# A change to a kernel

A Trainium2 kernel in raw Bass. Each change is traced through the code before it is run; then its result is given, and at the end why.

## The inputs

From the reference program:

~~~python
kernel_name = 'mk_sandwich_d4_jaxref_r8_c25b3a'
~~~

The reference program's inputs, by name, type and shape:

~~~text
L0_attn_x: float32 [1, 2048, 128]
L0_attn_ln1_w: float32 [128]
L0_attn_ln1_b: float32 [128]
L0_attn_ln2_w: float32 [128]
L0_attn_ln2_b: float32 [128]
L0_attn_time_decay: float32 [128]
L0_attn_time_first: float32 [128]
L0_attn_tmk: float32 [128]
L0_attn_tmv: float32 [128]
L0_attn_tmr: float32 [128]
L0_attn_att_kw: float32 [128, 128]
L0_attn_att_vw: float32 [128, 128]
L0_attn_att_rw: float32 [128, 128]
L0_attn_att_ow: float32 [128, 128]
L0_attn_f_tmk: float32 [128]
L0_attn_f_tmr: float32 [128]
L0_attn_f_kw: float32 [512, 128]
L0_attn_f_rw: float32 [128, 128]
L0_attn_f_vw: float32 [128, 512]
L0_ffn_Win: float32 [128, 64]
L0_ffn_bin_: float32 [64]
L0_ffn_W1: float32 [64, 16]
L0_ffn_b1: float32 [64, 16]
L0_ffn_W2: float32 [64, 16]
L0_ffn_b2: float32 [64]
L0_ffn_Wout: float32 [64, 128]
L0_ffn_bout: float32 [128]
L1_attn_wq: float32 [128, 128]
L1_attn_wk: float32 [128, 128]
L1_attn_wv: float32 [128, 128]
L1_attn_wo: float32 [128, 128]
L1_attn_wg1: float32 [128, 8]
L1_attn_wg2: float32 [8, 128]
L1_attn_norm_w: float32 [128]
L1_ffn_k0: bool [256, 512]
L1_ffn_k1: bool [512, 512]
L1_ffn_k2: bool [512, 128]
L1_ffn_s0: float32 []
L1_ffn_s1: float32 []
L1_ffn_s2: float32 []
L2_attn_in_proj_weight: float32 [3072, 128]
L2_attn_in_proj_bias: float32 [3072]
L2_attn_out_proj_weight: float32 [128, 1024]
L2_attn_out_proj_bias: float32 [128]
L2_ffn_router_w: float32 [64, 128]
L2_ffn_e_bias: float32 [64]
L2_ffn_Wg: float32 [64, 128, 64]
L2_ffn_Wu: float32 [64, 128, 64]
L2_ffn_Wd: float32 [64, 64, 128]
L2_ffn_SWg: float32 [128, 128]
L2_ffn_SWu: float32 [128, 128]
L2_ffn_SWd: float32 [128, 128]
L3_attn_in_proj_w: float32 [512, 128]
L3_attn_conv_w: float32 [256, 1, 4]
L3_attn_conv_b: float32 [256]
L3_attn_x_proj_w: float32 [32, 256]
L3_attn_dt_proj_w: float32 [256, 256]
L3_attn_dt_proj_b: float32 [256]
L3_attn_A_log: float32 [256, 16]
L3_attn_D_param: float32 [256]
L3_attn_out_proj_w: float32 [128, 256]
L3_ffn_gate_w: float32 [16, 128]
L3_ffn_gate_bias: float32 [16]
L3_ffn_w1: float32 [16, 64, 128]
L3_ffn_w2: float32 [16, 128, 64]
L3_ffn_w3: float32 [16, 64, 128]
L3_ffn_ws1: float32 [64, 128]
L3_ffn_ws2: float32 [128, 64]
L3_ffn_ws3: float32 [64, 128]
~~~

## The kernel

This version passes the check below. Parts that the changes do not touch are left out, as marked.

~~~python
from contextlib import ExitStack, contextmanager
import concourse.bass as bass
import numpy as np
from concourse import mybir
P = 128
T = 2048
N = 512
CHUNKS = T // N
TILES = N // P
PAD = 4
LEAD = 3
F32 = mybir.dt.float32
# ... lines 13 to 19 left out
NORMS = ["pre0", "ln1", "ln2", "post0", "pre1", "post1", "pre2", "rms", "post2", "pre3", "post3",
         "pre4", "post4", "pre5", "post5", "pre6", "post6", "pre7", "post7"]
NORM = {name: i for i, name in enumerate(NORMS)}
# ... lines 23 to 28 left out
LAYOUT = [
    [("kw", 128), ("vw", 128), ("rw", 128), ("ow", 128), ("frw", 128), ("fkw", 512), ("fvw", 512),
     ("vec", 12)],
# ... lines 32 to 52 left out
def cols(c, off=0, n=N):
    return bass.ds(c * N + off, n) if not isinstance(c, int) else slice(c * N + off, c * N + off + n)
class Chain:
# ... lines 56 to 60 left out
    def wait(self, but=0):
        self.eng.wait_ge(self.sem, self.reg + (self.n - but))
    @contextmanager
    def each(self, count, per):
        start, reg = self.n, self.reg
        with self.eng.Fori(0, count) as i:
            self.reg = reg + i * per
            yield i
        assert self.n - start == per, (self.n - start, per)
        self.reg = reg
        self.n = start + count * per
def y_before(layer):
    return CHUNKS * (1 + sum(k not in CENTRED for k in range(layer)))
def hold(eng, sem, value):
    if not isinstance(value, int) or value > 0:
        eng.wait_ge(sem, value)
        if not isinstance(value, int):
            eng.nop(nofuse=True)
def at_least(eng, sem, value):
    if not isinstance(value, int) or value > 0:
        eng.wait_ge(sem, value)
def sandwich(nc, x, out, weights, bools, moe0, moe1, consts, selectors, rope):
    ctx = ExitStack()
    with ctx:
        def sb(name, shape, dt=F32):
            return ctx.enter_context(nc.sbuf_tensor(name, shape, dt))
# ... lines 87 to 93 stand in the diff
            q_bank2 k_bank2 g1_bank g2_bank k2_ready sigq_ready q_used g1_ready gate_ready
            m_ready md_ready me_ready s_ready rs_ready vb_bank vb_used st_ready
            qm_ready qm_used og_ready nrm_ready wo_bank setup2
            f_setup a1_bank a1_relu a2_bank a2_relu a3_bank
            comb_bank comb_ready
            lg_bank lg_ready sc_bank coef_ready ct_bank ct_ready
            g_bank u_bank sg_ready t_ready hid_ready e_done
            coef_stored coef_loaded0 coef_loaded1
            a_ready xs_bank xs_ready conv_ready xa_ready z_bank z_ready dt_bank dt_ready dl_ready du_ready bc_bank bc_read bcp_ready
            bb_bank cb_bank bs_ready da_ready db_ready hs_done hc_ready sum_done carry_saved
            x_hi_ready x_split gu_hi_ready gu_split d_hi_ready d_split hh_ready hl_ready
            sc_copied qr_ready fx_split a1_split a2_split
            yt_ready yg_ready mo_bank mo_ready sum_ready back_ready""".split()
        s = {n: ctx.enter_context(nc.semaphore(n)) for n in names}
        resid = sb("resid", [P, T])
        mean0 = sb("mean0", [P, T])
        normed = sb("normed", [P, T])
        y = sb("y", [P, T])
        sq = sb("sq", [P, T])
        rstd = sb("rstd", [P, T])
        tmp = sb("tmp", [P, T])
        with nc.sbuf_tensor("g", [P, 13, T + PAD], F32) as g:
            pass
        parts = sb("parts", [P, 13, T + PAD], F32R)
        arena = [sb(f"arena{i}", [P, ARENA[i]]) for i in range(2)]
        kbool_words = arena[1][:, 3100:3100 + 896].bitcast(mybir.dt.uint32)
# ... lines 120 to 122 left out
        neg_ident = sb("neg_ident", [P, P])
        coef_dram = nc.dram_tensor("coef_scratch", (80, T), F32).ap()
        small = sb("small", [P, 64])
        carry = sb("carry", [P, 32])
        ps = ctx.enter_context(nc.psum_tensor("ps", [P, 8, N], F32))
        ident, centring, averaging = (const[:, i * 128:(i + 1) * 128] for i in range(3))
        sel_bc = sel
        def W(layer, name, a=0, b=None):
            lo, hi = AT[layer][name]
            return arena[layer % 2][:, lo + a:(hi if b is None else lo + b)]
        def derived(layer, a, b):
            return arena[layer % 2][:, WIDTH[layer] + a:WIDTH[layer] + b]
        def G(i, c, off=0, n=N):
            return g[:, i, cols(c, off, n)]
        def turned(a, n_experts):
            per_bank = N // n_experts
            at = (a % per_bank) * n_experts
            return ps[:, 4 + a // per_bank, at:at + n_experts]
        def nam_hidden(j):
            return g[:, j // 4, (j % 4) * N:(j % 4 + 1) * N]
        def nam_parts(j):
            return [parts[:, k + j // 4, (j % 4) * N:(j % 4 + 1) * N] for k in (2, 4)]
        def nam_lo_of(j):
            return "nam_lo_dve" if j % 2 == 0 else "nam_lo_pool"
        def two_of(a, b, k):
            return g[:, a if k % 4 < 2 else b, 2 * (k % 2) * N:2 * (k % 2 + 1) * N].rearrange("p (r n) -> p r n", r=2)
        def H(c):
            return normed[:, cols(c)]
        def fast_states(e):
            home = (1, 3, 10, 5)[e // 2]
            return g[:, home, (e % 2) * 2 * N:(e % 2 + 1) * 2 * N].rearrange("p (r n) -> p r n", r=2)
        def fast_decay(c):
            return ps[:, 1 + c, :]
        def v_bank(k):
# ... lines 157 to 162 stand in the diff
        nam_b1, nam_bout = small[:, 0:8], small[:, 8:9]
        scales = small[:, 9:12]
        comb_bias, comb_sum = small[:, 12:13], small[:, 52:53]
        one = small[:, 13:14]
        eps5, eps6 = small[:, 49:50], small[:, 50:51]
        sign0, sign1, sign2 = parts[:, 6, 0:512], parts[:, 7, 0:2048], parts[:, 6, 512:1024]
        hid1 = [parts[:, k, 0:T] for k in (2, 3)]
        hid2 = [parts[:, k, 0:T] for k in (4, 5)]
        comb, comb_t = derived(4, 0, 128), derived(4, 128, 256)
        wo_normed = derived(2, 0, 128)
        wout_centred = derived(6, 0, 256)
        neg_a = small[:, 16:48]
        diag_d = g[:, 12, 1536:1792].rearrange("p (i n) -> p i n", i=2)
        sc_rows = g[:, 0, 0:T]
        coef_rows = g[0:64, 4, 0:T]
        coef_wide = [g[:, 2 + k, 0:T] for k in range(2)]
        bc_rows = g[0:96, 12, 0:1536].bitcast(BF16)
        pair_w = [g[:, 7, i * PAIR:(i + 1) * PAIR] for i in range(2)]
        x_hi, x_lo, hid_hi, hid_lo = (parts[:, k, 0:T] for k in (8, 9, 10, 11))
        w_hi = [parts[:, 12, 2 * i * PAIR:(2 * i + 1) * PAIR] for i in range(2)]
        w_lo = [parts[:, 12, (2 * i + 1) * PAIR:2 * (i + 1) * PAIR] for i in range(2)]
        x_tiles = x.rearrange("(c a p) f -> p c a f", a=TILES, p=P)
        out_tiles = out.rearrange("(c a p) f -> p c a f", a=TILES, p=P)
        x_in = g[:, 11:13, 0:1024]
        carried = carry.rearrange("p (i n) -> p i n", i=2)
        def states(k):
# ... lines 189 to 194 left out
        def _(sp):
# ... lines 196 to 201 left out
            for layer in range(LAYERS):
                if layer >= 2:
                    sp.wait_ge(s["centred"], CHUNKS * (layer + 1))
                sp.dma_start(arena[layer % 2][:, 0:WIDTH[layer]],
                             weights[:, lo:lo + WIDTH[layer]]).then_inc(s["w_loaded"], 16)
                sp.wait_ge(s["w_loaded"], 16 * (layer + 1))
# ... lines 208 to 250 left out
        def _(pe):
            def mm(o, lhsT, rhs, start=True, stop=True, **kw):
                return nc.tensor.matmul(o, lhsT, rhs, start=start, stop=stop, **kw)
# ... lines 254 to 258 left out
                by = "sq_act" if name in ACT_SQUARES else "sq_pool"
                k = (ACT_SQUARES if name in ACT_SQUARES else POOL_SQUARES).index(name)
                for c in range(CHUNKS):
                    pe.wait_ge(s[by], k * CHUNKS + c + 1)
                    mm(ps[:, bank + c, :], matrix, sq[:, cols(c)]).then_inc(s["var_ready"], 1)
            def boundary(layer):
                if layer not in CENTRED:
                    centre(y_before(layer), lambda c: y[:, cols(c)], 0)
                if layer == 3:
                    pe.wait_ge(s["comb_ready"], 2)
                variance(f"post{layer}")
                if layer + 1 < LAYERS:
                    variance(f"pre{layer + 1}")
            def h(layer, c):
                pe.wait_ge(s["h_ready"], layer * CHUNKS + c + 1)
            def three_passes(o, w, x, start=True, stop=True):
                mm(o, w[0], x[0], start, False, skip_group_check=True)
                mm(o, w[0], x[1], False, False, skip_group_check=True)
                return mm(o, w[1], x[0], False, stop, skip_group_check=True)
            pe.wait_ge(s["consts_loaded"], 16)
            for c in range(CHUNKS):
                pe.wait_ge(s["x_loaded"], 16 * CHUNKS)
                for a in range(TILES):
                    last = nc.tensor.transpose(ps[:, c, a * P:(a + 1) * P],
                                               x_in[:, c // 2, (c % 2) * 512 + a * P:(c % 2) * 512 + (a + 1) * P],
                                               ident)
# ... lines 285 to 290 stand in the diff
                return mm(o, last_w[w], G(0, c, 0), False, True)
# ... lines 292 to 311 stand in the diff
            for c in range(CHUNKS):
                pe.wait_ge(s["rw_ready"], c + 1)
                mm(ps[:, c, :], W(0, "ow"), G(4, c)).then_inc(s["ow_bank"], 1)
            for c in range(CHUNKS):
                pe.wait_ge(s["x1_ready"], c + 1)
                mm(ps[:, 4 + c, :], centring, G(5, c)).then_inc(s["centred"], 1)
            variance("ln2", 0)
            for c in range(CHUNKS):
                pe.wait_ge(s["mix_ready"], c + 1)
                mm(ps[:, c, :], W(0, "frw"), G(4, c)).then_inc(s["fr_bank"], 1)
            pe.wait_ge(s["sr2_ready"], CHUNKS)
            for c in range(CHUNKS):
                pe.wait_ge(s["relu_ready"], 4 * c)
                for m in range(4):
                    mm(ps[:, m, :], W(0, "fkw", m * 128, m * 128 + 128), G(2, c)).then_inc(s["fk_bank"], 1)
                for m in range(4):
                    pe.wait_ge(s["kk_ready"], 4 * c + m + 1)
                    last = mm(ps[:, 4 + c, :], W(0, "fvw", m * 128, m * 128 + 128),
                              g[:, 7, m * N:(m + 1) * N], m == 0, m == 3)
                last.then_inc(s["fv_bank"], 1)
            boundary(0)
            pe.wait_ge(s["w_loaded"], 32)
            pe.wait_ge(s["nam_setup"], 1)
            h(1, 3)
            mm(ps[:, 7, 0:1], W(1, "wout")[0:64], W(1, "b2")[0:64]).then_inc(s["nam_bias_bank"], 1)
# ... lines 337 to 346 left out
            pe.wait_ge(s["w_loaded"], 48)
# ... lines 348 to 360 left out
            def spread_v(k):
# ... lines 362 to 364 left out
                mm(ps[:, v_bank(k), :], W(2, "wv", e * 128, e * 128 + 128), H(c)).then_inc(s["vb_bank"], 1)
# ... lines 366 to 385 left out
            pe.wait_ge(s["x_ready"], 4 * CHUNKS)
# ... lines 387 to 399 left out
            for c in range(CHUNKS):
# ... lines 401 to 412 left out
                else:
                    pe.wait_ge(s["w_loaded"], 80)
# ... lines 415 to 436 left out
            def experts(layer, n_experts, pairs, order, r0):
                pe.wait_ge(s["w_loaded"], 16 * (layer + 1))
# ... lines 439 to 442 left out
                pe.wait_ge(s["x_ready"], CHUNKS * (layer + 1))
                for c in range(CHUNKS):
                    pe.wait_ge(s["lg_ready"], CHUNKS * order + c + 1)
                    for a in range(c * TILES, (c + 1) * TILES):
                        last = nc.tensor.transpose(turned(a, n_experts), sc_rows[0:n_experts, a * P:(a + 1) * P],
                                                   ident[0:n_experts, 0:n_experts])
# ... lines 449 to 480 left out
                for c in range(CHUNKS):
                    for a in range(TILES):
                        at = (c * TILES + a) * n_experts
                        last = nc.tensor.transpose(ps[0:n_experts, 4 + c, a * P:(a + 1) * P],
                                                   y[:, at:at + n_experts], ident)
# ... lines 486 to 496 left out
            pe.wait_ge(s["w_loaded"], 7 * 16)
# ... lines 498 to 532 left out
            def sum_n(nb, step, stop=False):
                pe.wait_ge(s["hc_ready"], step + 1)
                for i in range(2):
                    last = mm(ps[:, i, :], ident, tmp[:, (2 * nb + i) * N:(2 * nb + i + 1) * N], False, stop,
# ... lines 537 to 541 left out
            pe.sem_inc(s["sum_done"], 2)
# ... lines 543 to 577 left out
            for c in range(CHUNKS):
                pe.wait_ge(s["sum_ready"], c + 1)
                for a in range(TILES):
                    last = nc.tensor.transpose(ps[:, 4 + c, a * P:(a + 1) * P],
                                               g[:, 9, c * N + a * P:c * N + (a + 1) * P], ident)
                last.then_inc(s["raw_ready"], 1)
        @block.scalar
        def _(act):
            chain = Chain(act, s["act_chain"])
            def f(o, i, func, **kw):
                return nc.scalar.activation(o, i, func, **kw)
            def use_log_exp():
                act.preload_act_table_set("natural_log_exp_and_others")
            def square(name, src, sem, base, **bias):
                k = ACT_SQUARES.index(name)
                for c in range(CHUNKS):
                    act.wait_ge(s[sem], base + c + 1)
                    f(sq[:, cols(c)], src(c), ACT.Square, **bias).then_inc(s["sq_act"], 1)
            def rstd_of(name, eps, bank=4):
                k = NORM[name]
                for c in range(CHUNKS):
                    act.wait_ge(s["var_ready"], k * CHUNKS + c + 1)
                    chain(f(rstd[:, cols(c)], ps[:, bank + c, :], ACT.Ln, bias=eps))
                    chain.wait()
                    f(rstd[:, cols(c)], rstd[:, cols(c)], ACT.Exp, scale=-0.5).then_inc(s["rstd_ready"], 1)
            def boundary(layer):
                square(f"post{layer}", lambda c: ps[:, c, :], "centred", CHUNKS * (layer + 2),
                       **(dict(bias=comb_bias) if layer == 4 else {}))
                rstd_of(f"post{layer}", eps5)
                if layer + 1 < LAYERS:
                    rstd_of(f"pre{layer + 1}", eps5)
            use_log_exp()
            act.wait_ge(s["zeroed"], 1)
# ... lines 611 to 624 stand in the diff
                last.then_inc(s[used], 1)
                act.wait_ge(s[used], c + 1)
                pair = g[:, slot:slot + 2, cols(c)]
                f(pair, pair, ACT.Exp, scale=-1.0).then_inc(s[done], 1)
            for c in range(CHUNKS):
                act.wait_ge(s["kd_bank"], c + 1)
                clipped_exps(c, 11, small[:, 15:16], small[:, 14:15], "eb_clipped", "eb_ready")
                clipped_exps(c, 1, W(0, "vec", 7, 8), neg_bonus, "kd_used", "ee_ready")
            for c in range(CHUNKS):
                act.wait_ge(s["r_bank"], c + 1)
                f(G(7, c), ps[:, c, :], ACT.Sigmoid, bias=r_bias).then_inc(s["sr_ready"], 1)
            use_log_exp()
            for c in range(CHUNKS):
                act.wait_ge(s["den_ready"], c + 1)
                chain(f(y[:, cols(c)], y[:, cols(c)], ACT.Ln))
                chain.wait()
                f(y[:, cols(c)], y[:, cols(c)], ACT.Exp, scale=-1.0).then_inc(s["rd_ready"], 1)
            square("ln2", lambda c: ps[:, 4 + c, :], "centred", CHUNKS)
            rstd_of("ln2", eps5, 0)
            for c in range(CHUNKS):
                act.wait_ge(s["fr_bank"], c + 1)
                f(G(8, c), ps[:, c, :], ACT.Sigmoid).then_inc(s["sr2_ready"], 1)
            use_log_exp()
            for c in range(CHUNKS):
                act.wait_ge(s["kk_ready"], 4 * c)
                for m in range(4):
# ... lines 651 to 659 left out
            for c in range(CHUNKS):
                act.wait_ge(s["nam_s_bank"], c + 1)
                for j in range(8):
                    if c:
                        act.wait_ge(s[nam_lo_of(j)], 4 * (c - 1) + j // 2 + 1)
                    f(nam_hidden(j), ps[:, c, :], ACT.Relu,
                      scale=W(1, "w1", j, j + 1), bias=nam_b1[:, j:j + 1]).then_inc(s["nam_relu"], 1)
# ... lines 667 to 670 left out
            for c in range(CHUNKS):
                act.wait_ge(s["k_bank2"], c + 1)
                f(G(0, c), ps[:, c, :], ACT.Copy).then_inc(s["k2_ready"], 1)
                act.wait_ge(s["q_bank2"], c + 1)
                f(G(5, c), ps[:, 4 + c, :], ACT.Sigmoid).then_inc(s["sigq_ready"], 1)
            for c in range(CHUNKS):
                act.wait_ge(s["g1_bank"], c + 1)
                f(tmp[0:8, cols(c)], ps[0:8, c, :], ACT.Copy).then_inc(s["g1_ready"], 1)
# ... lines 679 to 682 left out
            for c in range(CHUNKS):
                act.wait_ge(s["md_ready"], c + 1)
                f(G(3, c), G(3, c), ACT.Exp)
                f(G(4, c), G(4, c), ACT.Exp).then_inc(s["me_ready"], 1)
            for c in range(CHUNKS):
                act.wait_ge(s["s_ready"], c + 1)
                chain(f(rstd[:, cols(c)], G(2, c, 1), ACT.Ln))
                chain.wait()
                f(rstd[:, cols(c)], rstd[:, cols(c)], ACT.Exp, scale=-1.0).then_inc(s["rs_ready"], 1)
# ... lines 692 to 695 left out
            def first(c):
                act.wait_ge(s["a1_split"], 4 * c)
                for m in range(4):
                    act.wait_ge(s["a1_bank"], 4 * c + m + 1)
                    f(g[:, 0, m * N:(m + 1) * N], ps[:, m, :], ACT.Relu, scale=scales[:, 0:1])\
                        .then_inc(s["a1_relu"], 1)
            first(0)
            for c in range(CHUNKS):
                act.wait_ge(s["a2_split"], 4 * c)
                for m in range(4):
                    act.wait_ge(s["a2_bank"], 4 * c + m + 1)
                    f(g[:, 1, m * N:(m + 1) * N], ps[:, 4 + m, :], ACT.Relu, scale=scales[:, 1:2])\
# ... lines 708 to 710 left out
                else:
                    act.wait_ge(s["comb_bank"], 1)
                    f(comb_t, ps[:, 0, 0:128], ACT.Copy)
                    f(comb_sum, ps[:, 1, 0:1], ACT.Identity, bias=W(4, "bo")).then_inc(s["comb_ready"], 1)
                act.wait_ge(s["a3_bank"], c + 1)
                f(y[:, cols(c)], ps[:, 7, :], ACT.Copy, scale=scales[:, 2:3]).then_inc(s["y_ready"], 1)
            act.wait_ge(s["comb_bank"], 2)
            f(comb, ps[:, 6, 0:128], ACT.Copy)
            f(comb_bias, ps[:, 5, 0:1], ACT.Copy).then_inc(s["comb_ready"], 1)
            boundary(3)
            boundary(4)
            def experts(layer, n_experts, pairs, order, r0):
                base1, base0 = (0, 0) if layer == 5 else (17, 16)
                for c in range(CHUNKS):
                    act.wait_ge(s["h_ready"], CHUNKS * layer + c + 1)
                    f(x_hi[:, cols(c)], H(c), ACT.Copy).then_inc(s["x_hi_ready"], 1)
                    act.wait_ge(s["lg_bank"], CHUNKS * order + c + 1)
                    f(sc_rows[0:n_experts, cols(c)], ps[0:n_experts, c, :], ACT.Sigmoid).then_inc(s["lg_ready"], 1)
                def gate_up_hi(r, slot, loaded):
                    act.wait_ge(s[f"pair_loaded{slot}"], loaded)
                    at_least(act, s["u_bank"], 4 * r - 4)
                    f(w_hi[slot][:, 0:256], pair_w[slot][:, 0:256], ACT.Copy).then_inc(s["gu_hi_ready"], 1)
                def down_hi(r, slot):
                    at_least(act, s["e_done"], 4 * r - 4)
                    f(w_hi[slot][:, 256:384], pair_w[slot][:, 256:384], ACT.Copy).then_inc(s["d_hi_ready"], 1)
# ... lines 736 to 740 left out
                def hidden_hi(n, c):
                    act.wait_ge(s["hid_ready"], n + 1)
                    at_least(act, s["e_done"], n - 3)
                    f(hid_hi[:, cols(c)], g[:, 6, (c % 2) * N:(c % 2 + 1) * N], ACT.Copy).then_inc(s["hh_ready"], 1)
# ... lines 745 to 757 left out
                f(g[:, 1, 0:w], ps[:, 4:6, :].rearrange("p b n -> p (b n)")[:, 0:w], ACT.Copy)\
                    .then_inc(s["sc_copied"], 1)
                round_of(r0, 1, 16 * (base0 + 1))
                for c in range(CHUNKS):
                    act.wait_ge(s["ct_bank"], CHUNKS * order + c + 1)
                    f(coef_rows[0:n_experts, cols(c)], ps[0:n_experts, 4 + c, :], ACT.Copy)\
# ... lines 764 to 771 left out
                for c in range(CHUNKS):
                    act.wait_ge(s["e_done"], CHUNKS * (r0 + pairs) + c + 1)
                    f(y[:, cols(c)], ps[:, c, :], ACT.Copy).then_inc(s["y_ready"], 1)
            experts(5, 64, 32, 0, 0)
            boundary(5)
            act.wait_ge(s["w_loaded"], 7 * 16)
            act.wait_ge(s["a_ready"], 1)
            f(neg_a, W(6, "a_log"), ACT.Exp).then_inc(s["a_ready"], 1)
            for c in range(CHUNKS):
                for i in range(2):
                    act.wait_ge(s["xs_bank"], 2 * c + i + 1)
                    f(g[:, 8 + i, cols(c, LEAD)], ps[:, 4 * i + c, :], ACT.Copy).then_inc(s["xs_ready"], 1)
# ... lines 784 to 791 left out
            for c in range(CHUNKS):
                for i in (1, 0):
# ... lines 794 to 796 left out
                    chain.wait()
                    chain(f(G(8 + i, c), G(8 + i, c), ACT.Exp, scale=-1.0))
                    chain.wait()
                    f(G(8 + i, c), G(8 + i, c), ACT.Ln, bias=one).then_inc(s["dt_ready"], 1)
            act.wait_ge(s["mo_bank"], 1)
            f(wout_centred, ps[:, 0, 0:256], ACT.Copy).then_inc(s["mo_ready"], 1)
            act.wait_ge(s["dl_ready"], CHUNKS)
            act.wait_ge(s["a_ready"], 3)
            def state_step(c, k, n, saved=None):
# ... lines 806 to 809 left out
                f(g[:, 8, k * N:(k + 1) * N], ps[:, B_BANK, :], ACT.Copy).then_inc(s["bs_ready"], 1)
                hold(act, s["hs_done"], step + 1)
                for i in range(2):
                    f(decays(nb, i), G(4 + i, c), ACT.Exp,
                      scale=neg_a[:, bass.ds(n + 16 * i, 1)]).then_inc(s["da_ready"], 1)
                if saved is not None:
                    f(carried[:, :, bass.ds(saved, 1)], states((k + 2) % 4)[:, :, N - 1:N], ACT.Copy)\
# ... lines 817 to 823 left out
            def sums_out(c):
                hold(act, s["sum_done"], 16 * c + 18)
                for i in range(2):
                    f(G(i, c), ps[:, i, :], ACT.Copy).then_inc(s["yt_ready"], 1)
            act.sem_inc(s["yt_ready"], 1)
            for n in (0, 1):
                state_step(0, n, n)
            with act.Fori(0, CHUNKS - 1) as c:
                states_2_to_15(c)
                for n in (0, 1):
                    state_step(c + 1, n, n, 14 + n)
                sums_out(c)
            states_2_to_15(CHUNKS - 1)
            sums_out(CHUNKS - 1)
            boundary(6)
            experts(7, 16, 8, 1, 33)
            boundary(7)
            for c in range(CHUNKS):
                act.wait_ge(s["raw_ready"], CHUNKS + c + 1)
                f(G(10, c), ps[:, 4 + c, :], ACT.Copy).then_inc(s["back_ready"], 1)
        @block.gpsimd
        def _(pool):
            pv = nc.gpsimd
            def square(name, src, sem, base):
                for c in range(CHUNKS):
                    pool.wait_ge(s[sem], base + c + 1)
                    pv.tensor_tensor(sq[:, cols(c)], src(c), src(c), ALU.mult).then_inc(s["sq_pool"], 1)
            def R(c):
                return resid[:, cols(c)]
            square("pre0", R, "x_ready", 0)
            square("ln1", H, "h_ready", 0)
            def token_shift(base):
# ... lines 856 to 861 stand in the diff
                    pool.wait_ge(s["x_hi_ready"], CHUNKS * order + c + 1)
                    pv.tensor_tensor(x_lo[:, cols(c)], H(c), x_hi[:, cols(c)].bitcast(F32), ALU.subtract)\
                        .then_inc(s["x_split"], 1)
                def weights_lo(r, slot, a, b, ready, done):
                    pool.wait_ge(s[ready], r + 1)
                    pv.tensor_tensor(w_lo[slot][:, a:b], pair_w[slot][:, a:b], w_hi[slot][:, a:b].bitcast(F32),
                                     ALU.subtract).then_inc(s[done], 1)
                def gate_up_lo(r, slot):
                    weights_lo(r, slot, 0, 256, "gu_hi_ready", "gu_split")
                def down_lo(r, slot):
                    weights_lo(r, slot, 256, 384, "d_hi_ready", "d_split")
                def round_of(r, slot, following=True):
                    for c in range(CHUNKS):
                        if following and c == 1:
                            gate_up_lo(r + 1, 1 - slot)
                        pool.wait_ge(s["hh_ready"], 4 * r + (c + 1))
                        pv.tensor_tensor(hid_lo[:, cols(c)], g[:, 6, (c % 2) * N:(c % 2 + 1) * N],
                                         hid_hi[:, cols(c)].bitcast(F32), ALU.subtract).then_inc(s["hl_ready"], 1)
                    if following:
                        down_lo(r + 1, 1 - slot)
                gate_up_lo(r0, 1)
                down_lo(r0, 1)
                round_of(r0, 1)
                round_of(r0 + 1, 0)
                with pool.Fori(0, pairs // 2 - 1) as i:
# ... lines 887 to 889 left out
            for layer in range(1, LAYERS):
                square(f"pre{layer}", R, "x_ready", CHUNKS * layer)
                if layer == 1:
                    for c in range(CHUNKS):
                        for j in range(1, 8, 2):
                            hi, lo = nam_parts(j)
                            pool.wait_ge(s["nam_hi"], 4 * c + j // 2 + 1)
                            pv.tensor_tensor(lo, nam_hidden(j), hi.bitcast(F32), ALU.subtract)\
# ... lines 898 to 902 left out
                if layer == 2:
                    for c in range(CHUNKS):
                        pool.wait_ge(s["m_ready"], c + 1)
                        pv.tensor_tensor(G(3, c), G(1, c, 0), G(1, c, 1), ALU.subtract)
                        pv.tensor_tensor(G(4, c), G(0, c), G(1, c, 1), ALU.subtract).then_inc(s["md_ready"], 1)
                    pool.wait_ge(s["rope_loaded"], 16)
                    for c in range(CHUNKS):
                        pool.wait_ge(s["q_used"], c + 1)
                        pv.tensor_tensor(G(8, c), G(5, c), G(10, c), ALU.mult)
                        pv.tensor_tensor(G(9, c), G(5, c), G(11, c), ALU.mult).then_inc(s["qr_ready"], 1)
                    pool.wait_ge(s["qr_ready"], CHUNKS)
                    for c in range(CHUNKS):
                        for e in range(8):
# ... lines 916 to 919 left out
                            pv.tensor_tensor(
                                g[:, 2, 2 * par * N:(2 * par + 2) * N].rearrange("p (r n) -> p r n", r=2),
                                fast_states(e), g[:, 8:10, cols(c)], ALU.mult).then_inc(s["qm_ready"], 1)
                if layer == 6:
                    pool.wait_ge(s["du_ready"], CHUNKS)
                    pool.sem_inc(s["db_ready"], 4)
                    with pool.Fori(0, CHUNKS) as c:
                        with pool.Fori(0, 4) as m:
                            for k in range(4):
# ... lines 929 to 932 left out
                                pv.tensor_tensor(
                                    g[:, 10, 2 * nb * N:(2 * nb + 2) * N].rearrange("p (i n) -> p i n", i=2),
                                    g[:, 6:8, cols(c)],
                                    g[:, 8:9, k * N:(k + 1) * N].to_broadcast([P, 2, N]),
                                    ALU.mult).then_inc(s["db_ready"], 1)
        @block.vector
        def _(dve):
            v = nc.vector
            chain = Chain(dve, s["dve_chain"])
            def tt(o, a, b, op=ALU.mult):
                return v.tensor_tensor(o, a, b, op)
            def scale_by_rstd(name, o, src, done):
                for c in range(CHUNKS):
                    dve.wait_ge(s["rstd_ready"], NORM[name] * CHUNKS + c + 1)
                    tt(o(c), src(c), rstd[:, cols(c)]).then_inc(s[done], 1)
            def R(c):
                return resid[:, cols(c)]
            def boundary(layer):
                for c in range(CHUNKS):
                    dve.wait_ge(s["rstd_ready"], NORM[f"post{layer}"] * CHUNKS + c + 1)
                    if layer == 4:
                        chain(v.scalar_tensor_tensor(tmp[:, cols(c)], ps[:, c, :], comb_bias, rstd[:, cols(c)],
                                                     ALU.add, ALU.mult))
                    else:
                        chain(tt(tmp[:, cols(c)], ps[:, c, :], rstd[:, cols(c)]))
                    chain.wait()
                    tt(R(c), R(c), tmp[:, cols(c)], ALU.add).then_inc(s["x_ready"], 1)
                if layer + 1 < LAYERS:
# ... lines 961 to 1005 stand in the diff
                chain(v.scalar_tensor_tensor(G(3, c), ps[:, 4 + c, :], v_bias, G(12, c), ALU.add, ALU.mult))
                chain(v.tensor_tensor_scan(G(10, c, 1), G(11, c), G(12, c), g[:, 10, cols(c, 0, 1)],
                                           ALU.mult, ALU.add))
# ... lines 1009 to 1014 stand in the diff
                tt(y[:, cols(c)], y[:, cols(c)], G(2, c), ALU.add).then_inc(s["den_ready"], 1)
                chain(tt(G(4, c), G(1, c), G(9, c, 0)))
# ... lines 1017 to 1032 stand in the diff
                chain(tt(tmp[:, cols(c)], ps[:, 4 + c, :], rstd[:, cols(c)]))
                chain.wait()
                v.tensor_scalar(G(0, c, 1), tmp[:, cols(c)], ln2_w, ln2_b, ALU.mult, ALU.add)\
                    .then_inc(s["h1_ready"], 1)
            for c in range(CHUNKS):
                dve.wait_ge(s["d_ready"], c + 1)
                mix(G(2, c), f_tmk, c)
                mix(G(4, c), f_tmr, c).then_inc(s["mix_ready"], 1)
            for c in range(CHUNKS):
                dve.wait_ge(s["fv_bank"], c)
                for m in range(4):
                    dve.wait_ge(s["relu_ready"], 4 * c + m + 1)
                    tt(g[:, 7, m * N:(m + 1) * N], g[:, 6, m * N:(m + 1) * N], g[:, 6, m * N:(m + 1) * N])\
                        .then_inc(s["kk_ready"], 1)
            for c in range(CHUNKS):
                dve.wait_ge(s["sr2_ready"], c + 1)
                dve.wait_ge(s["fv_bank"], c + 1)
                chain(tt(tmp[:, cols(c)], G(8, c), ps[:, 4 + c, :]))
                chain.wait()
                tt(y[:, cols(c)], G(5, c), tmp[:, cols(c)], ALU.add).then_inc(s["y_ready"], 1)
            dve.wait_ge(s["w_loaded"], 32)
            v.scalar_tensor_tensor(nam_b1, W(1, "w1"), W(1, "bin"), W(1, "b1"), ALU.mult, ALU.add)
            for j in range(8):
                last = v.tensor_scalar(nam_wout[j], W(1, "wout"), W(1, "w2", j, j + 1), None, ALU.mult)
            chain(last)
            chain.wait()
            chain(v.tensor_copy(nam_w[0], derived(1, 0, 1024)))
            chain.wait()
            tt(nam_w[1], derived(1, 0, 1024), nam_w[0].bitcast(F32), ALU.subtract).then_inc(s["nam_setup"], 1)
            boundary(0)
            for c in range(CHUNKS):
                for j in range(8):
# ... lines 1065 to 1072 left out
                    chain.wait()
                    hi, lo = nam_parts(j - 1)
                    tt(lo, nam_hidden(j - 1), hi.bitcast(F32), ALU.subtract).then_inc(s["nam_lo_dve"], 1)
            boundary(1)
            dve.wait_ge(s["w_loaded"], 48)
            v.memset(g[:, 1, 0:1], 0.0)
            chain(v.memset(g[:, 2, 0:1], 1.0))
            chain.wait()
# ... lines 1081 to 1088 left out
            for c in range(CHUNKS):
                dve.wait_ge(s["me_ready"], c + 1)
                v.tensor_tensor_scan(G(2, c, 1), G(3, c), G(4, c), g[:, 2, cols(c, 0, 1)],
                                     ALU.mult, ALU.add).then_inc(s["s_ready"], 1)
                dve.wait_ge(s["s_ready"], c + 1)
            dve.wait_ge(s["wo_bank"], 1)
            v.tensor_scalar(wo_normed, ps[:, 7, 0:128], W(2, "norm_w"), None, ALU.mult).then_inc(s["setup2"], 1)
            dve.wait_ge(s["rope_loaded"], 16)
            for c in range(CHUNKS):
                dve.wait_ge(s["rs_ready"], c + 1)
                chain(tt(G(4, c), G(4, c), rstd[:, cols(c)]))
                chain.wait()
                chain(v.tensor_scalar(fast_decay(c), G(4, c), -1.0, 1.0, ALU.mult, ALU.add))
                tt(G(6, c), G(4, c), G(10, c))
                chain(tt(G(7, c), G(4, c), G(11, c)))
            chain.wait()
            dve.wait_ge(s["qr_ready"], CHUNKS)
            def inputs(k):
                dve.wait_ge(s["vb_bank"], k + 1)
                tt(two_of(0, 11, k), g[:, 6:8, cols(k // 8)],
                   ps[:, v_bank(k):v_bank(k) + 1, :].to_broadcast([P, 2, N])).then_inc(s["vb_used"], 1)
            inputs(0)
            for k in range(8 * CHUNKS):
# ... lines 1112 to 1118 left out
                for r in range(2):
                    state = fast_states(e)[:, r, :]
                    last = v.tensor_tensor_scan(state, fast_decay(c), two_of(0, 11, k)[:, r, :],
                                                state[:, N - 1:N] if c else 0.0, ALU.mult, ALU.add)
# ... lines 1123 to 1127 left out
            dve.wait_ge(s["w_loaded"], 64)
            dve.wait_ge(s["bools_loaded"], 16)
            tt(sign0, kbool[:, 0:512], kbool[:, 512:1024], ALU.subtract)
            v.tensor_scalar(sign1, kbool[:, 1024:3072], 2.0, -1.0, ALU.mult, ALU.add)
            v.tensor_scalar(sign2, kbool[:, 3072:3584], 2.0, -1.0, ALU.mult, ALU.add)
            v.tensor_scalar(scales[:, 0:1], W(3, "s", 0, 1), 4.0, None, ALU.mult)
            v.tensor_scalar(scales[:, 1:2], W(3, "s", 1, 2), 2.0, None, ALU.mult)
            v.tensor_copy(scales[:, 2:3], W(3, "s", 2, 3)).then_inc(s["f_setup"], 1)
            boundary(2)
            def split(o, src):
                chain(v.tensor_copy(o[0], src))
                chain.wait()
                return tt(o[1], src, o[0].bitcast(F32), ALU.subtract)
# ... lines 1141 to 1159 left out
            def experts(layer, E, pairs, groups, keep_groups, top, order, r0):
# ... lines 1161 to 1185 left out
                def step(ins):
                    chain(ins)
                    chain.wait()
# ... lines 1189 to 1204 left out
                dve.wait_ge(s["w_loaded"], 16 * (layer + 1))
                dve.wait_ge(s["sc_bank"], order + 1)
                dve.wait_ge(s["sc_copied"], order + 1)
                step(tt(by(biased, E), by(score, E), bias.unsqueeze(1).to_broadcast([P, tiles, E]), ALU.add))
                step(v.tensor_reduce(best, by(biased, size), AX_X, ALU.max))
                if layer == 5:
                    step(tt(by(equal, size), by(biased, size), over(best, size), ALU.is_equal))
                    step(v.tensor_reduce(count, by(equal, size), AX_X, ALU.add))
                    step(v.scalar_tensor_tensor(others, equal, -BIG, biased, ALU.mult, ALU.add))
# ... lines 1214 to 1216 left out
                    step(v.tensor_scalar(two, two, -1.0, BIG, ALU.add, ALU.mult))
                    step(tt(group, group, two, ALU.add))
                    step(tt(second, second, group, ALU.max))
                    step(tt(group, best, second, ALU.add))
# ... lines 1221 to 1230 left out
                step(tt(better, better, ahead, ALU.add))
                glu(4 * r0 + 2, 2)
                glu(4 * r0 + 3, 3)
                step(v.tensor_reduce(keep, by(better, groups), AX_X, ALU.add))
# ... lines 1235 to 1245 left out
                else:
                    step(v.tensor_scalar(keep, keep, -1.0, BIG, ALU.add, ALU.mult))
                    step(tt(by(kept, size), by(kept, size), over(keep, size), ALU.add))
# ... lines 1249 to 1258 left out
                weighted = v.scalar_tensor_tensor(coef, replaced, BIG, score, ALU.is_equal, ALU.mult)
# ... lines 1260 to 1263 left out
                if layer == 5:
                    step(v.tensor_reduce(total, by(coef, E), AX_X, ALU.add))
                    step(v.tensor_scalar(total, total, 1e-20, None, ALU.add))
                    step(v.reciprocal(share, total))
                    step(v.tensor_scalar(share, share, 2.5, None, ALU.mult))
# ... lines 1269 to 1277 left out
            dve.wait_ge(s["w_loaded"], 7 * 16)
            v.tensor_scalar(W(6, "a_log"), W(6, "a_log"), 80.0, None, ALU.min).then_inc(s["a_ready"], 1)
            dve.wait_ge(s["a_ready"], 2)
            v.tensor_scalar(neg_a, neg_a, -1.0, None, ALU.mult).then_inc(s["a_ready"], 1)
            for i in range(2):
                v.tensor_scalar(diag_d[:, i, :], ident, W(6, "d", i, i + 1), None, ALU.mult)
            chain(v.memset(g[:, 8:10, 0:LEAD], 0.0))
            chain.wait()
            for c in range(CHUNKS):
                dve.wait_ge(s["xs_ready"], 2 * c + 2)
                for j in range(4):
                    for i in range(2):
                        window, tap = g[:, 8 + i, cols(c, j)], W(6, "conv", 4 * i + j, 4 * i + j + 1)
                        if j == 0:
                            chain(v.tensor_scalar(G(4 + i, c), window, tap, None, ALU.mult))
                            continue
                        chain.wait(but=0 if (j, i) == (3, 1) else 1)
                        last = v.scalar_tensor_tensor(G(4 + i, c), window, tap, G(4 + i, c), ALU.mult, ALU.add)
# ... lines 1296 to 1302 left out
            def b_and_c(c):
# ... lines 1304 to 1306 left out
                chain.wait()
                v.tensor_tensor(rest, ps[0:96, c, :], high, ALU.subtract).then_inc(s["bc_read"], 1)
                dve.wait_ge(s["bc_read"], c + 1)
                chain(v.tensor_copy(mid, rest))
                chain.wait()
                chain(v.tensor_copy(high[32:64], mid[32:64]))
                v.tensor_tensor(high[64:96], rest[64:96], mid[64:96], ALU.subtract).then_inc(s["bcp_ready"], 1)
            b_and_c(0)
            for c in range(CHUNKS):
# ... lines 1316 to 1318 left out
                tt(g[:, 4:6, cols(c)], g[:, 8:10, cols(c)], g[:, 10:12, cols(c)], ALU.add)\
# ... lines 1320 to 1322 left out
            chain.wait()
            dve.wait_ge(s["bcp_ready"], CHUNKS)
            dve.sem_inc(s["hs_done"], 2)
            dve.sem_inc(s["carry_saved"], 4)
            def scan(k, n, step):
# ... lines 1328 to 1330 left out
                for i in range(2):
                    at = slice((2 * (k % 2) + i) * N, (2 * (k % 2) + i + 1) * N)
                    ins = v.tensor_tensor_scan(states(k)[:, i, :], decays(k % 2, i), g[:, 10, at],
                                               carry[:, bass.ds(n + 16 * i, 1)], ALU.mult, ALU.add)
# ... lines 1335 to 1359 left out
            for c in range(CHUNKS):
                dve.wait_ge(s["x_ready"], LAYERS * CHUNKS + c + 1)
                tt(G(9, c), R(c), mean0[:, cols(c)], ALU.add).then_inc(s["sum_ready"], 1)
def kernel(**inputs):
# ... lines 1364 to 1393 left out
    packed = [
        dict(kw=L(0, "att_kw").T, vw=L(0, "att_vw").T, rw=L(0, "att_rw").T, ow=L(0, "att_ow").T,
             frw=L(0, "f_rw").T, fkw=L(0, "f_kw").T, fvw=tiled(L(0, "f_vw").T),
             vec=_np.stack([L(0, n) for n in ("ln1_w", "ln1_b", "ln2_w", "ln2_b", "tmk", "tmv", "tmr",
                                              "time_first", "f_tmk", "f_tmr", "time_decay")]
# ... lines 1399 to 1426 left out
        E, Hn, I = gate.shape
# ... lines 1428 to 1464 left out
~~~

## The check

Each version is built for the chip and then run in the instruction-level simulator with its race detector on. The run must end, and the outputs must be finite and agree with the reference within bounds. A version can fail by a data race, a semaphore race, a deadlock, NaN or inf, wrong values, a read of memory that it has not written, or a refusal by the build. The simulator fills memory that was never written with NaN and refuses most reads of bytes that still belong to an earlier tile.

## Change 1, to the kernel above

~~~diff
--- before.py
+++ after.py
@@ -87,7 +87,7 @@
         names = """w_loaded bools_loaded sel_loaded consts_loaded x_loaded rope_loaded pair_loaded0 pair_loaded1
             out_stored y_ready x_ready h_ready centred sq_act sq_pool var_ready rstd_ready
             dve_chain act_chain zeroed raw_ready
-            h1_ready d_ready mix_ready k_bank v_bank r_bank sr_ready pp_ready mixed_ready bias_bank bias_ready
+            h1_ready d_ready mix_ready k_bank v_bank r_bank sr_ready pp_ready rest_ready decay_negated mixed_ready bias_bank bias_ready srd_ready
             kd_bank kd_used eb_clipped eb_ready ee_ready den_ready rd_ready rw_ready decay_ready ow_bank x1_ready
             fr_bank fk_bank relu_ready kk_ready fv_bank sr2_ready
             nam_s_bank nam_relu nam_used nam_hi nam_lo_dve nam_lo_pool nam_setup nam_bias_bank nam_bias
@@ -157,6 +157,7 @@
             return 5 + k % 3
         now_w = {w: derived(0, 256 * i, 256 * i + 128) for i, w in enumerate(("kw", "vw", "rw"))}
         last_w = {w: derived(0, 256 * i + 128, 256 * i + 256) for i, w in enumerate(("kw", "vw", "rw"))}
+        rest_of = {w: small[:, 56 + i:57 + i] for i, w in enumerate(("kw", "vw", "rw"))}
         v_bias, r_bias, neg_bonus = small[:, 53:54], small[:, 54:55], small[:, 55:56]
         nam_wout = [derived(1, j * 128, (j + 1) * 128) for j in range(8)]
         nam_w = [parts[:, 12, k * 1024:(k + 1) * 1024] for k in range(2)]
@@ -285,6 +286,10 @@
                 last.then_inc(s["raw_ready"], 1)
             centre(0, lambda c: y[:, cols(c)], 4)
             variance("pre0", 0)
+            pe.wait_ge(s["w_loaded"], 16)
+            pe.wait_ge(s["x_ready"], CHUNKS)
+            mm(ps[:, 7, 0:1], W(0, "vw"), W(0, "vec", 1, 2))
+            mm(ps[:, 7, 1:2], W(0, "rw"), W(0, "vec", 1, 2)).then_inc(s["bias_bank"], 1)
             variance("ln1", 0)
             def shifted(o, w, c):
                 mm(o, now_w[w], G(0, c, 1), True, False)
@@ -292,20 +297,19 @@
             def less_last_max(c):
                 pe.wait_ge(s["pp_ready"], c + 1)
                 mm(ps[:, c, :], neg_ident[:, :], G(8, c, 0), False, True, skip_group_check=True).then_inc(s["kd_bank"], 1)
-            pe.wait_ge(s["w_loaded"], 16)
-            pe.wait_ge(s["x_ready"], CHUNKS)
-            mm(ps[:, 7, 0:1], W(0, "vw"), W(0, "vec", 1, 2))
-            mm(ps[:, 7, 1:2], W(0, "rw"), W(0, "vec", 1, 2)).then_inc(s["bias_bank"], 1)
+            def k_of(c):
+                pe.wait_ge(s["h1_ready"], c + 1)
+                shifted(ps[:, c, :], "kw", c).then_inc(s["k_bank"], 1)
+            pe.wait_ge(s["rest_ready"], 1)
             pe.wait_ge(s["mixed_ready"], 1)
-            pe.wait_ge(s["bias_ready"], 1)
-            for c in range(CHUNKS):
-                pe.wait_ge(s["h1_ready"], c + 1)
-                pe.wait_ge(s["rstd_ready"], CHUNKS * (NORM["ln1"] + 1))
-                shifted(ps[:, c, :], "kw", c).then_inc(s["k_bank"], 1)
-                if c:
-                    less_last_max(c - 1)
+            k_of(0)
+            for c in range(CHUNKS):
+                if c + 1 < CHUNKS:
+                    k_of(c + 1)
+                less_last_max(c)
+                if c == CHUNKS - 1:
+                    pe.wait_ge(s["bias_ready"], 1)
                 shifted(ps[:, 4 + c, :], "vw", c).then_inc(s["v_bank"], 1)
-            less_last_max(CHUNKS - 1)
             for c in range(CHUNKS):
                 pe.wait_ge(s["kd_used"], c + 1)
                 shifted(ps[:, c, :], "rw", c).then_inc(s["r_bank"], 1)
@@ -611,14 +615,19 @@
             for c in range(CHUNKS):
                 act.wait_ge(s["raw_ready"], c + 1)
                 f(y[:, cols(c)], ps[:, c, :], ACT.Copy).then_inc(s["y_ready"], 1)
+            act.wait_ge(s["w_loaded"], 16)
+            f(small[:, 15:16], W(0, "vec", 10, 11), ACT.Exp).then_inc(s["decay_ready"], 1)
+            act.wait_ge(s["rest_ready"], 1)
+            for w, k in (("kw", 4), ("vw", 5), ("rw", 6)):
+                f(now_w[w], W(0, w), ACT.Copy, scale=W(0, "vec", k, k + 1))
+                last = f(last_w[w], W(0, w), ACT.Copy, scale=rest_of[w])
+            last.then_inc(s["mixed_ready"], 1)
             rstd_of("pre0", eps5, 0)
             rstd_of("ln1", eps5, 0)
-            act.wait_ge(s["w_loaded"], 16)
-            f(small[:, 15:16], W(0, "vec", 10, 11), ACT.Exp).then_inc(s["decay_ready"], 1)
             act.wait_ge(s["bias_bank"], 1)
             f(v_bias, ps[:, 7, 0:1], ACT.Copy)
             f(r_bias, ps[:, 7, 1:2], ACT.Copy).then_inc(s["bias_ready"], 1)
-            act.wait_ge(s["mixed_ready"], 1)
+            act.wait_ge(s["decay_negated"], 1)
             def clipped_exps(c, slot, over, under, used, done):
                 f(G(slot, c), ps[:, c, :], ACT.Relu, bias=over)
                 last = f(G(slot + 1, c), ps[:, c, :], ACT.Relu, scale=-1.0, bias=under)
@@ -856,6 +865,10 @@
                 for c in range(CHUNKS):
                     pool.wait_ge(s["h1_ready"], base + c + 1)
                     pv.tensor_tensor(G(1, c), G(0, c, 1), G(0, c, 0), ALU.subtract).then_inc(s["d_ready"], 1)
+            for c in range(CHUNKS):
+                pool.wait_ge(s["sr_ready"], c + 1)
+                pool.wait_ge(s["rd_ready"], c + 1)
+                pv.tensor_tensor(G(7, c), G(7, c), y[:, cols(c)], ALU.mult).then_inc(s["srd_ready"], 1)
             token_shift(CHUNKS)
             def experts(layer, pairs, order, r0):
                 for c in range(CHUNKS):
@@ -961,45 +974,44 @@
                     scale_by_rstd(f"pre{layer + 1}", H, R, "h_ready")
             for k, value in ((13, 1.0), (49, 1e-5), (50, 1e-6)):
                 v.memset(small[:, k:k + 1], value)
-            v.memset(g[:, 0, 0:1], 0.0)
             v.memset(g[:, 8, 0:1], -1e38)
             v.memset(g[:, 9:11, 0:1], 0.0)
             chain(v.memset(carry[:, :], 0.0))
             v.memset(small[:, 51:52], 0.0).then_inc(s["zeroed"], 1)
+            vec = [W(0, "vec", k, k + 1) for k in range(12)]
+            ln1_w, ln1_b, ln2_w, ln2_b, tmk, tmv, tmr, bonus, f_tmk, f_tmr = vec[:10]
+            w_decay = small[:, 14:15]
             dve.wait_ge(s["consts_loaded"], 16)
+            v.tensor_scalar(neg_ident[:, :], ident, -1.0, None, ALU.mult)
+            dve.wait_ge(s["w_loaded"], 16)
+            for w, amount in (("kw", tmk), ("vw", tmv), ("rw", tmr)):
+                v.tensor_scalar(rest_of[w], amount, -1.0, 1.0, ALU.mult, ALU.add)
+            v.tensor_scalar(neg_bonus, bonus, -1.0, None, ALU.mult)
+            chain(v.tensor_scalar(g[:, 0, 0:1], ln1_b, -1.0, None, ALU.mult))
+            chain.wait()
+            dve.sem_inc(s["rest_ready"], 1)
             for c in range(CHUNKS):
                 dve.wait_ge(s["centred"], c + 1)
                 tt(mean0[:, cols(c)], y[:, cols(c)], ps[:, 4 + c, :], ALU.subtract)
                 v.tensor_copy(R(c), ps[:, 4 + c, :]).then_inc(s["x_ready"], 1)
             scale_by_rstd("pre0", H, R, "h_ready")
-            vec = [W(0, "vec", k, k + 1) for k in range(12)]
-            ln1_w, ln1_b, ln2_w, ln2_b, tmk, tmv, tmr, bonus, f_tmk, f_tmr = vec[:10]
-            w_decay = small[:, 14:15]
             dve.wait_ge(s["decay_ready"], 1)
-            chain(v.tensor_scalar(w_decay, small[:, 15:16], -1.0, None, ALU.mult))
-            dve.wait_ge(s["w_loaded"], 16)
-            for w, amount in (("kw", tmk), ("vw", tmv), ("rw", tmr)):
-                v.tensor_scalar(now_w[w], W(0, w), amount, None, ALU.mult)
-                chain(v.tensor_scalar(last_w[w], W(0, w), amount, None, ALU.mult))
-            chain.wait()
-            for w in ("kw", "vw", "rw"):
-                v.tensor_tensor(last_w[w], W(0, w), last_w[w], ALU.subtract)
-            v.tensor_scalar(neg_ident[:, :], ident, -1.0, None, ALU.mult)
-            v.tensor_scalar(neg_bonus, bonus, -1.0, None, ALU.mult)
-            v.tensor_scalar(g[:, 0, 0:1], ln1_b, -1.0, None, ALU.mult).then_inc(s["mixed_ready"], 1)
+            v.tensor_scalar(w_decay, small[:, 15:16], -1.0, None, ALU.mult).then_inc(s["decay_negated"], 1)
             for c in range(CHUNKS):
                 dve.wait_ge(s["rstd_ready"], NORM["ln1"] * CHUNKS + c + 1)
                 v.scalar_tensor_tensor(G(0, c, 1), H(c), ln1_w, rstd[:, cols(c)], ALU.mult, ALU.mult)\
                     .then_inc(s["h1_ready"], 1)
             def mix(o, amount, c):
                 return v.scalar_tensor_tensor(o, G(1, c), amount, G(0, c, 0), ALU.mult, ALU.add)
-            for c in range(CHUNKS):
+            def running_max(c):
                 dve.wait_ge(s["k_bank"], c + 1)
                 if c:
                     dve.wait_ge(s["pp_ready"], c)
+                else:
+                    dve.wait_ge(s["decay_negated"], 1)
                 v.tensor_tensor_scan(G(8, c, 1), w_decay.to_broadcast([P, N]), ps[:, c, :],
                                      g[:, 8, cols(c, 0, 1)], ALU.add, ALU.max).then_inc(s["pp_ready"], 1)
-            for c in range(CHUNKS):
+            def average(c):
                 dve.wait_ge(s["eb_ready"], c + 1)
                 dve.wait_ge(s["v_bank"], c + 1)
                 dve.wait_ge(s["bias_ready"], 1)
@@ -1009,6 +1021,8 @@
                 chain.wait()
                 chain(v.tensor_tensor_scan(G(9, c, 1), G(11, c), G(3, c), g[:, 9, cols(c, 0, 1)],
                                            ALU.mult, ALU.add))
+                if c + 2 < CHUNKS:
+                    running_max(c + 2)
                 dve.wait_ge(s["ee_ready"], c + 1)
                 chain(tt(y[:, cols(c)], G(1, c), G(10, c, 0)))
                 chain.wait()
@@ -1017,16 +1031,25 @@
                 chain(v.scalar_tensor_tensor(tmp[:, cols(c)], ps[:, 4 + c, :], v_bias, G(2, c), ALU.add, ALU.mult))
                 chain.wait()
                 chain(tt(G(4, c), G(4, c), tmp[:, cols(c)], ALU.add))
-            for c in range(CHUNKS):
-                chain.wait()
-                dve.wait_ge(s["rd_ready"], c + 1)
-                chain(tt(G(4, c), G(4, c), y[:, cols(c)]))
-                chain.wait()
-                dve.wait_ge(s["sr_ready"], c + 1)
+            def gated(c):
+                if c == 0:
+                    chain.wait()
+                dve.wait_ge(s["srd_ready"], c + 1)
                 tt(G(4, c), G(4, c), G(7, c)).then_inc(s["rw_ready"], 1)
-            for c in range(CHUNKS):
+            def add_to_x(c):
                 dve.wait_ge(s["ow_bank"], c + 1)
                 tt(G(5, c), H(c), ps[:, c, :], ALU.add).then_inc(s["x1_ready"], 1)
+            running_max(0)
+            running_max(1)
+            for c in range(CHUNKS):
+                average(c)
+            gated(0)
+            gated(1)
+            gated(2)
+            add_to_x(0)
+            gated(3)
+            for c in range(1, CHUNKS):
+                add_to_x(c)
             v.memset(g[:, 0, 0:1], 0.0)
             for c in range(CHUNKS):
                 dve.wait_ge(s["rstd_ready"], NORM["ln2"] * CHUNKS + c + 1)
~~~

### Trace

1. Hunks in order.
   - Names: adds `rest_ready`, `decay_negated`, `srd_ready`.
   - `rest_of`: three columns, `small[:, 56:59]`.
   - PE: the bias matmuls into `ps[:, 7, 0:2]` move ahead of `variance("ln1", 0)`.
   - PE: the k/v loop is re-ordered by `k_of`. The `rstd_ready` wait is dropped, and `bias_ready` moves to c = 3.
   - ACT: takes over writing `now_w` and `last_w`, and its `mixed_ready` wait becomes `decay_negated`.
   - Pool: new loop, `G(7, c)` times `y`, incrementing `srd_ready`.
   - DVE: setup moves to the front; `running_max`, `average`, `gated` and `add_to_x` are interleaved.

2. New names and operands. `small` is `[P, 64]`, so columns 56 to 58 are inside it, and the printed aliases end at 55 (`neg_bonus`); left-out lines are not judged. Three more semaphores are taken from the 256 that the Trainium skill gives a NeuronCore, of which some are reserved. `scale=rest_of[w]` is a [P, 1] pointer operand, which ScalarE accepts. The Pool product has SBUF operands only, so the ban on PSUM for GpSimd is respected.

3. Values of the mixed weights. `vec` packs tmk, tmv, tmr at 4, 5, 6, and ACT uses k = 4, 5, 6 for kw, vw, rw. `rest_of` is amount times -1 plus 1. So `last_w` = W(1 - amount), formerly W - W·amount: the same up to rounding. The scale is per partition in both versions.

4. Does ACT read `rest_of` before it is written? DVE waits `w_loaded` 16, issues the three `rest_of` writes, `neg_bonus`, then `chain(... g[:, 0, 0:1] ...)`, then `chain.wait()` and `dve.sem_inc(s["rest_ready"], 1)`. The increment is a sequencer action, which alone would prove nothing, but the wait on the chained instruction precedes it. The Trainium skill describes VectorE's queue as strict FIFO, so the chained last write finishes after the writes ahead of it. The chain count is 2 there (the carry memset and this one), so the -1e38 in `g[:, 8, 0:1]` and the zeros in slots 9 and 10 are covered as well.

5. Column 0 of slot 0 loses its early memset. Its new first writer is the `-ln1_b` instruction; PE's first read, `G(0, 0, 0)`, follows `pe.wait_ge(s["rest_ready"], 1)`. `neg_ident` is covered by that wait too.

6. `now_w` and `last_w`: six ACT writes, the last incrementing `mixed_ready`; PE waits for it before `k_of(0)`. ACT is FIFO, so the five earlier writes are in. Their W inputs follow `act.wait_ge(s["w_loaded"], 16)`.

7. `small[:, 15:16]` is written by ACT and later used as an ACT bias. Same-engine order is not visibility, so a wait is needed. DVE waits `decay_ready`, negates, increments `decay_negated`; ACT waits `decay_negated` before the clipped exponentials. That orders both columns 14 and 15. `running_max(0)` also waits `decay_negated`, so DVE's own read of `w_decay` is fenced; later trips follow the first.

8. Bias matmuls in bank 7. The bank last held the centred chunk 3. PE waits `x_ready` 4, whose increment sits on the `tensor_copy` after the `mean0` read, so both DVE reads are over. The second matmul's start clears bits, not data, and nothing accumulates there. ACT copies both columns and raises `bias_ready`. The next writer of bank 7 is `shifted(ps[:, 4 + c, :], "vw", c)` at c = 3, directly after `pe.wait_ge(s["bias_ready"], 1)`. Banks 4, 5, 6 never held the bias, so trips 0 to 2 need no such wait.

9. Dropped `rstd_ready` wait. `k_of(c)` overwrites bank c, which holds the ln1 variance. `h1_ready` c+1 follows `rstd_ready` 4+c+1, incremented by the Exp after `chain.wait()` on the Ln that reads bank c. So bank c is free; ACT may still read bank c+1, a different bank. `G(0, c, 0)` needs chunk c-1's last column, also covered by c+1.

10. Accumulation: `less_last_max(c)` adds with start False onto bank c after `pp_ready` c+1, so the DVE scan has read it. Between them PE starts only banks c+1 and, on other trips, 4+c. Bits in bank c stay set by its own k matmuls.

11. Do PE and DVE deadlock?
    - DVE: `running_max(0)`, `(1)` need `k_bank` 1, 2; PE issues `k_of(0)`, `k_of(1)` with no `pp_ready` wait.
    - PE c = 0: `less_last_max(0)` has pp 1, then v 0. `average(0)` needs eb 1 and v 1, and gets them; its `running_max(2)` needs `k_bank` 3, from PE c = 1, which starts with `k_of(2)`.
    - PE c = 1: pp 2 already exists. `average(1)` then runs `running_max(3)`, needing `k_bank` 4 from PE c = 2, ahead of `less_last_max(2)`.
    - PE c = 2 needs pp 3, raised inside `average(0)`; PE c = 3 needs pp 4, raised inside `average(1)`. No cycle closes.

12. Setup cycle: ACT blocks on `rest_ready` before `rstd_of("pre0")`, but DVE raises it before any `centred` or `rstd_ready` wait, needing only constants and weights. The `decay_negated` increment needs rstd of pre0, which ACT produces ahead of that wait. `bias_bank` comes before the ln1 variance that ACT consumes first. All forward.

13. Does interleaving `running_max(c + 2)` harm slot 8? It writes columns (c+2)·512+1 onwards; pending PE reads for c+1 end at (c+2)·512-1. No overlap. It touches neither the chain count nor `G(9)`, `G(10)` or `y`; the `chain.wait()` after `chain(tt(y...))` still covers the G(9) scan.

14. The Pool product. `G(7, c)` is written by the r sigmoid (`sr_ready`), `y` by the reciprocal Exp (`rd_ready`); Pool waits for both at c+1. The order G4·y·sigmoid becomes G4·(sigmoid·y), the same value. Pool blocks here before `token_shift(CHUNKS)`, which needs ln2's h1, a later product; its earlier ln1 squares are already done. ACT's sigmoid and reciprocal loops wait on nothing from this loop.

15. `gated`: `chain.wait()` only at c = 0, yet by then all four averages have been issued and the full count is awaited, so every `G(4, c)` is complete. `add_to_x(0)` needs `ow_bank` 1, which needs `rw_ready` 1 from `gated(0)`. PE's ow loop finishes after `gated(3)`, which precedes `add_to_x(1)`. The ow write to bank c follows `rw_ready`, hence `srd_ready`, hence the ACT sigmoid's read of that bank. Later rewrites of `G(7)` and `y` by DVE come after its `srd_ready` waits.

16. Weighing: no fault is found. The riskiest new access is the bias in bank 7 against v chunk 3, closed by `if c == CHUNKS - 1:` with the `bias_ready` wait; next is ACT's early read of `rest_of`, closed by `act.wait_ge(s["rest_ready"], 1)`. The forecast is that the version passes, with residual doubt for left-out uses of `small` 56 to 58.

Verdict before the run: it passes the check (chance of passing: 90 in 100).

### Result

The version passed the check. It also gave the right result on a Trainium2 chip.

## Why change 1 passed

A near version failed with a data race:

~~~text
RaceCondition: Single-core race (core 0)
WRITE(g) without proper synchronization with prior op WRITE(g) which is DVE instruction #4, but this WRITE is only synchronized with DVE instructions through #0.
Prior Instruction I-4633 : DVE Memset out=[dt.float32@g_set:[[26676, 128], [1, 1]]] mode=Const constant=0 
Current Instruction I-4645 : DVE TensorScalarPtr out=[dt.float32@g_set:[[26676, 128], [1, 1]]] in=[dt.float32@arena0_set+1665:[[4096, 128], [1, 1]], -1] op0=AluOpType.mult reverse0=False op1=AluOpType.bypass reverse1=False apply_transpose=False is_tensor_scalar_addr=False is_scalar_tensor_tensor=False is_tensor_tensor_scan=False negate_second_output=False  update:S[dve_chain]++1
~~~

From that version to this one:

~~~diff
--- before.py
+++ after.py
@@ -975,5 +975,4 @@
             for k, value in ((13, 1.0), (49, 1e-5), (50, 1e-6)):
                 v.memset(small[:, k:k + 1], value)
-            v.memset(g[:, 0, 0:1], 0.0)
             v.memset(g[:, 8, 0:1], -1e38)
             v.memset(g[:, 9:11, 0:1], 0.0)
~~~

The riskiest place is column 0 of slot 0 in `g`. The setup moved to the front, so `chain(v.tensor_scalar(g[:, 0, 0:1], ln1_b, -1.0, None, ALU.mult))` now stands before the first `chain.wait()` on VectorE.

The near version differs by one line: it keeps `v.memset(g[:, 0, 0:1], 0.0)` ahead of that write. Its message names both: prior I-4633, a Memset of that column, and I-4645, the multiply with `update:S[dve_chain]++1`, synchronized "only ... through #0". Dropping the memset leaves the `ln1_b` write as the only early writer, and the `chain.wait()` before `dve.sem_inc(s["rest_ready"], 1)` guards PE's read.

In the kernel before change 1 the same pair stood apart: a `chain.wait()` came after the chained `last_w` writes and before the `ln1_b` write, so the memset was covered.

The deciding rule comes from the message: a second write of the same bytes by VectorE still needs a wait or an explicit drain. The Trainium skill calls VectorE strict FIFO and shows a stale same-engine read after write without a semaphore; it does not say what two unwaited writes do. The near version on a chip: not run.

The trace in hindsight. The forecast was right. Steps 4 and 5 decided it: the memset is gone, and the wait precedes `rest_ready`. Step 5 did not ask whether the memset would have raced with the write that replaces it.

Step 10 is false: "PE starts only banks c+1 and, on other trips, 4+c". Between `k_of(c)` and `less_last_max(c)`, for c of at least 1, PE also writes bank c-1 by `less_last_max(c-1)` and bank 3+c by the v matmul; bank c stays untouched, so the conclusion holds. Step 14 is false in "the same value": the product is regrouped, equal up to rounding.

Step 2 rested on left-out lines for columns 56 to 58; the pass gives no sign of a clash there.

To carry over. When setup instructions on VectorE move ahead of a wait, list every earlier unwaited write of the same bytes, an initial memset included, and check that a wait or an explicit drain separates the two or that the earlier write is gone.
